# A change to a kernel

A Trainium2 kernel in raw Bass. Each change is traced through the code before it is run; then its result is given, and at the end why.

## The inputs

From the reference program:

~~~python
kernel_name = 'mk_adaln_d2_jaxref_r8_e86b7f'
~~~

The reference program's inputs, by name, type and shape:

~~~text
L0_attn_x: float32 [8, 1024, 128]
L0_attn_Wq: float32 [512, 128]
L0_attn_Wk: float32 [512, 128]
L0_attn_Wv: float32 [1024, 128]
L0_ffn_w_q: float32 [128, 2048]
L0_ffn_bn_gamma: float32 [2048]
L0_ffn_bn_beta: float32 [2048]
L0_ffn_keys: float32 [8, 32, 2, 128]
L0_ffn_down_embed: float32 [1024, 128]
L0_ffn_up_embed: float32 [1024, 128]
L0_c: float32 [8, 128]
L0_wmod: float32 [128, 768]
L1_attn_W_qkva: float32 [384, 128]
L1_attn_gamma: float32 [128]
L1_ffn_W_r: float32 [128, 128]
L1_ffn_W_k: float32 [128, 128]
L1_ffn_W_v: float32 [128, 128]
L1_ffn_mu_r: float32 [128]
L1_ffn_mu_k: float32 [128]
L1_c: float32 [8, 128]
L1_wmod: float32 [128, 768]
~~~

## The kernel

This version passes the check below. Parts that the changes do not touch are left out, as marked.

~~~python
from contextlib import ExitStack
import concourse.bass as bass
from concourse import mybir
P = 128
B, N, D = 8, 1024, 128
TB = N // P
TT = B * TB
H, R = 8, 64
G = 16
NK, TOPK = 32, 8
STEPS_LOOP = 79
LN_EPS, BN_EPS, NORM_EPS = 1e-5, 1e-5, 1e-12
# ... lines 13 to 18 left out
F16 = mybir.dt.float16
U16 = mybir.dt.uint16
U32 = mybir.dt.uint32
def spread(ap, axis, count):
    ap = ap.unsqueeze(axis)
    shape = list(ap.shape)
    shape[axis] = count
    return ap.broadcast_to(shape)
# ... lines 27 to 33 left out
def build_modulation(nc, tag, cT, wmod, small_ident, mod, last_gate, ones, banks):
    with ExitStack() as ctx:
        c_sb = ctx.enter_context(nc.sbuf_tensor(f"c_sb{tag}", [P, B], F32))
        w_sb = ctx.enter_context(nc.sbuf_tensor(f"wmod_sb{tag}", [P, 6 * D], F32))
        e_sb = ctx.enter_context(nc.sbuf_tensor(f"e_sb{tag}", [P, 3, B], F32))
        id_sb = ctx.enter_context(nc.sbuf_tensor(f"small_ident{tag}", [B, B], F32))
        pick = ctx.enter_context(nc.sbuf_tensor(f"pick{tag}", [B, B, P], F32))
        rows = ctx.enter_context(nc.sbuf_tensor(f"mod_rows{tag}", [B, 6 * D], F32))
# ... lines 42 to 50 left out
        steps = ctx.enter_context(nc.semaphore(f"mod_steps{tag}"))
        block = ctx.enter_context(nc.Block())
        def part(k):
            return slice(k * 384, (k + 1) * 384)
        @block.sync
        def _(sp):
            sp.dma_start(c_sb[:], cT).then_inc(loaded, 16)
            sp.dma_start(id_sb[:], small_ident).then_inc(loaded, 16)
            sp.dma_start(w_sb[:], wmod).then_inc(loaded, 16)
        @block.scalar
        def _(act):
            act.wait_ge(loaded, 48)
            nc.scalar.activation(e_sb[:, 0, :], c_sb[:], ACT.Exp, scale=-1.0).then_inc(exp_done, 1)
            for b in range(B):
                act.wait_ge(bank_full, 2 * b + 1)
                nc.scalar.activation(mod[:, 0:3, b, :], banks[b % 2][:, 0:384].rearrange("p (j d) -> p j d", j=3), ACT.Copy).then_inc(low_read, 1)
        @block.tensor
        def _(pe):
            pe.wait_ge(loaded, 48)
            pe.wait_ge(silu_ready, 1)
            for k in range(2):
                mm = nc.tensor.matmul(banks[0][0:B, k * 512:k * 512 + 384], e_sb[:, 1, :], w_sb[:, part(k)], start=True, stop=True)
            mm.then_inc(rows_full, 1)
            pe.wait_ge(rows_ready, 1)
            for b in range(B):
# ... lines 76 to 78 left out
                for k in range(2):
                    nc.tensor.matmul(banks[b % 2][:, k * 512:k * 512 + 384], pick[:, b, :], rows[:, part(k)], start=True, stop=True).then_inc(bank_full, 1)
        @block.vector
        def _(dve):
# ... lines 83 to 88 left out
            nc.vector.tensor_tensor(e_sb[:, 1, :], e_sb[:, 2, :], c_sb[:], ALU.mult).then_inc(silu_ready, 1)
# ... lines 90 to 109 left out
def build_attention(nc, x_dram, w_qk, wv, xt, mod, ident, ident_dram, half_neg, bank2, ring, obank, x_scratch):
    with ExitStack() as ctx:
        def sb(name, shape, dt=F32):
            return ctx.enter_context(nc.sbuf_tensor(name, shape, dt))
        def sem(name):
            return ctx.enter_context(nc.semaphore(name))
# ... lines 116 to 156 left out
        steps = sem("attn_steps")
        turns = sem("turns")
        primed = [hT_ready, lo_ready, v_ready, rows_maxed, neg_ready, *st_free, *o_read]
        def iteration_uses(b, h):
            g, last = b * H + h, b == B - 1
# ... lines 162 to 210 left out
        def _(sp):
            sp.dma_start(xt[:, 0:TB, :], x_dram[:, 0:TB, :]).then_inc(first_x_loaded, 16)
            sp.dma_start(w_qk_sb[:], w_qk).then_inc(w_loaded, 16)
            sp.dma_start(ident[:], ident_dram).then_inc(w_loaded, 16)
            sp.dma_start(wv_sb[:], wv).then_inc(w_loaded, 16)
            for b in range(1, B):
                sp.dma_start(xt[:, b * TB:(b + 1) * TB, :], x_dram[:, b * TB:(b + 1) * TB, :]).then_inc(x_loaded, 16)
            with sp.Fori(0, B) as b:
                sp.wait_ge(x_ready, b + 1)
                sp.dma_start(x_scratch[:, bass.ds(b * TB, TB), :], xt[:, bass.ds(b * TB, TB), :]).then_inc(x_stored, 16)
        @block.gpsimd
        def _(pool):
# ... lines 223 to 234 left out
            def body(b, first, last):
                for h in range(H):
                    g = b * H + h
                    for s in range(2 * TB):
# ... lines 239 to 242 left out
                        if not last and h == 4 and s == 1:
# ... lines 244 to 249 left out
        def _(act):
            def wait_full(b, at):
                act.wait_ge(ring_full[bank_of(at)], filled(b, at))
            def turned_h(b, ahead):
                for k in range(2):
                    at = located(b, "t", ahead, k)
                    wait_full(b, at)
                    nc.scalar.activation(hT[:, k * HALF:(k + 1) * HALF], ring[bank_of(at)][:], ACT.Copy).then_inc(hT_ready, 1)
            def q_and_k(b, h):
# ... lines 259 to 261 left out
                for k in range(2):
                    cols = slice(k * HALF, (k + 1) * HALF)
# ... lines 264 to 266 left out
                    nc.scalar.activation(q_hh[s][0:R, cols], bank[0:R, :], ACT.Copy).then_inc(hi_ready, 1)
                    nc.scalar.activation(k_hl[s][0:R, cols], bank[R:P, :], ACT.Copy).then_inc(hi_ready, 1)
                    nc.scalar.activation(q_hh[s][R:P, cols], bank[0:R, :], ACT.Copy).then_inc(hi_ready, 1)
            def v_out(b, h):
# ... lines 271 to 273 left out
                for k in range(2):
                    at = located(b, "v", h, k)
                    wait_full(b, at)
                    nc.scalar.activation(v_one[h % 2][:, 4 * k:4 * k + 4, 0:D], ring[bank_of(at)][:].rearrange("p (m d) -> p m d", m=4), ACT.Copy).then_inc(v_ready, 1)
            def negated_max(b, h):
                for k in range(2):
                    at = located(b, "r", h, k)
                    wait_full(b, at)
                    nc.scalar.activation(q_lm[h % 2][R:R + 1, k * HALF:(k + 1) * HALF], ring[bank_of(at)][0:1, :], ACT.Copy, scale=-1.0).then_inc(neg_ready, 1)
# ... lines 283 to 288 left out
            def body(b, first, last):
                for h in range(H):
                    more = not (last and h == H - 1)
                    for s in range(2 * TB):
# ... lines 293 to 297 left out
                        if s == 14 and h == H - 2 and not last:
                            turned_h(b, 1)
                    if not (last and h >= H - 2):
# ... lines 301 to 309 left out
        def _(dve):
# ... lines 311 to 318 left out
            def norm_step(link, n, src, dst, scale, shift, count, ready, before_dst=None):
                mean, total, var, rstd = (stats[:, j, :] for j in range(4))
                if n == 0:
                    nc.vector.sem_inc(turns, 1)
                    link(nc.vector.tensor_reduce(mean, src, AX.X, ALU.add))
                    link(nc.vector.tensor_scalar(mean, mean, 1.0 / D, None, ALU.mult))
                elif n == 1:
                    link(nc.vector.tensor_tensor(centred[:], src, spread(mean, 2, D), ALU.subtract))
                elif n == 2:
                    link(nc.vector.tensor_tensor(h_tok[:], centred[:], centred[:], ALU.mult))
                elif n == 3:
                    link(nc.vector.tensor_reduce(total, h_tok[:], AX.X, ALU.add))
                elif n == 4:
                    nc.vector.tensor_scalar(var, total, 1.0 / D, LN_EPS, ALU.mult, ALU.add).then_inc(var_ready, 1)
                elif n == 5:
                    dve.wait_ge(rstd_ready, count)
                    link(nc.vector.tensor_tensor(centred[:], centred[:], spread(rstd, 2, D), ALU.mult))
                elif n == 6:
                    link(nc.vector.tensor_tensor(centred[:], centred[:], scale, ALU.mult))
# ... lines 338 to 341 left out
            def tiles_of(b):
                return xt[:, bass.ds(b * TB, TB), :] if not isinstance(b, int) else xt[:, b * TB:(b + 1) * TB, :]
            def row(j, b):
                return spread(mod[:, j, bass.ds(b, 1), :].rearrange("p o d -> p (o d)"), 1, TB)
            def first_norm(link, n, b, count):
                norm_step(link, n, tiles_of(b), h_tok[:], row(1, b), row(0, b), count, h_ready)
            def second_norm(link, n, b, count):
                norm_step(link, n, tiles_of(b), tiles_of(b), row(4, b), row(3, b), count, h2_ready, (x_stored, 16 * b + 16))
            def q_and_k(b, h):
# ... lines 351 to 353 left out
                for k in range(2):
                    cols = slice(k * HALF, (k + 1) * HALF)
                    bank = ring[bank_of(located(b, "p", h, k))]
                    dve.wait_ge(hi_ready, 6 * g + 3 * k + 3)
                    nc.vector.tensor_tensor(q_lm[s][0:R, cols], bank[0:R, :], q_hh[s][0:R, cols].bitcast(F32), ALU.subtract).then_inc(lo_ready, 1)
                    nc.vector.tensor_tensor(k_hl[s][R:P, cols], bank[R:P, :], k_hl[s][0:R, cols].bitcast(F32), ALU.subtract).then_inc(lo_ready, 1)
# ... lines 360 to 372 left out
            def gather_output(link, g, h, half, j):
# ... lines 374 to 377 left out
                if h % H == 0:
                    out = nc.vector.tensor_scalar(acc[:, tile, :], o[:, 0:D], recip[:, tile:tile + 1], None, ALU.mult)
                else:
                    dve.wait_ge(o_read[j % 2], 2 * u + j // 2 + 1)
                    out = nc.vector.scalar_tensor_tensor(acc[:, tile, :], o[:, 0:D], recip[:, tile:tile + 1], acc[:, tile, :], ALU.mult, ALU.add)
                out.then_inc(o_read[j % 2], 1)
            def residual(link, b):
                for r in range(2):
                    dve.wait_ge(o_read[r], (b + 1) * (4 * H) + 1)
                link(nc.vector.tensor_tensor(acc[:], acc[:], row(2, b), ALU.mult))
                nc.vector.tensor_tensor(tiles_of(b), tiles_of(b), acc[:], ALU.add).then_inc(x_ready, 1)
                dve.wait_ge(x_ready, b + 1)
            def body(b, first, last, base):
                link = Chain(dve, steps, base)
                for h in range(H):
                    more = not (last and h == H - 1)
                    for s in range(2 * TB):
# ... lines 395 to 408 left out
                        if s >= 11 and h in (3, 4) and not last:
# ... lines 410 to 413 left out
                    if not (last and h >= H - 2):
                        q_and_k(b, h + 2)
                return link.n
            link = Chain(dve, steps, 0)
            dve.wait_ge(w_loaded, 48)
            link(nc.vector.tensor_copy(ident_r[:], ident[:]))
# ... lines 420 to 435 left out
            link = Chain(dve, steps, done)
# ... lines 437 to 443 left out
        def _(pe):
            pe.wait_ge(w_loaded, 48)
            pe.wait_ge(consts, 5)
            def take(b, at):
                if at >= 2:
                    sem_, count = released(b, at - 2)
                    pe.wait_ge(sem_, count + 1)
# ... lines 451 to 453 left out
            def turn_h(b, ahead):
                pe.wait_ge(h_ready, b + ahead + 1)
                for k in range(2):
                    at = located(b, "t", ahead, k)
                    bank = take(b, at)
                    for i in range(4):
                        mm = nc.tensor.transpose(bank[:, i * P:(i + 1) * P], h_tok[:, 4 * k + i, :], ident[:])
                    give(at, mm)
# ... lines 462 to 467 left out
            def v_of(b, h):
                for k in range(2):
                    at = located(b, "v", h, k)
                    bank = take(b, at)
                    for i in range(4):
                        t = 4 * k + i
                        mm = nc.tensor.matmul(bank[:, i * D:(i + 1) * D], hT[:, t * P:(t + 1) * P], wv_sb[:, h % H, :], start=True, stop=True)
                    give(at, mm)
# ... lines 476 to 483 left out
            def turn_max(b, h):
                pe.wait_ge(max_ready, b * H + h + 1)
                for k in range(2):
                    at = located(b, "r", h, k)
                    bank = take(b, at)
                    for i in range(4):
                        mm = nc.tensor.matmul(bank[0:1, i * P:(i + 1) * P], row_max[:, 4 * k + i:4 * k + i + 1], ident_r[:], start=True, stop=True)
                    give(at, mm)
            def scores(b, h, s):
# ... lines 493 to 498 left out
                keys, queries = slice(i * P, (i + 1) * P), slice(half * HALF, (half + 1) * HALF)
                nc.tensor.matmul(st[s % 4], k_hl[w][:, keys], q_hh[w][:, queries], start=True, stop=False)
                nc.tensor.matmul(st[s % 4], k_h1[w][:, keys], q_lm[w][:, queries], start=False, stop=True).then_inc(st_full[s % 4], 1)
            def products(g, h, half, i):
# ... lines 503 to 509 left out
                cols = slice(j * P, (j + 1) * P)
                for m in range(4 * (i % 2), 4 * (i % 2) + 4):
                    mm = nc.tensor.matmul(obank[j % 2][:, 0:D + 1], probs[:, half, m, cols], v_one[h % 2][:, m, :], start=(m == 0), stop=(m == TB - 1))
                if i % 2 == 1:
                    mm.then_inc(o_full[j % 2], 1)
            def body(b, first, last):
                for h in range(H):
                    more = not (last and h == H - 1)
                    for s in range(2 * TB):
# ... lines 519 to 528 left out
                        if s == 13 and h == H - 2 and not last:
                            turn_h(b, 1)
                    if not (last and h >= H - 2):
# ... lines 532 to 534 left out
            for i in range(TB):
                score_rows(0, 0, i)
            v_of(0, 0)
            turn_max(0, 0)
            q_and_k(0, 1, 0)
            batches(pe, body)
            for i in (6, 7):
                products(B * H - 1, H - 1, 0, i)
# ... lines 543 to 549 stand in the diff
            return ctx.enter_context(nc.sbuf_tensor(name, shape, dt))
        def sem(name):
            return ctx.enter_context(nc.semaphore(name))
        wq_sb = sb("pk_wq", [P, G, P])
        wqT = sb("pk_wqT", [P, G, D])
        keysT = sb("keysT", [P, G, NK])
        keys_s = sb("keys_scaled", [P, G, NK])
        gamma = sb("pk_gamma", [P, G])
# ... lines 558 to 564 left out
        experts_loaded = sem("pk_experts_loaded")
        consts_made = sem("pk_consts_made")
# ... lines 567 to 576 left out
        keys_ready = sem("pk_keys")
        bias_done = sem("pk_bias")
        tables_done = sem("pk_tables")
        steps = sem("pk_steps")
        block = ctx.enter_context(nc.Block())
        @block.sync
        def _(sp):
            for dst, src in ((wq_sb, "w_q"), (wqT, "w_qT"), (keysT, "keysT"), (gamma, "bn_gamma"), (beta, "bn_beta")):
# ... lines 585 to 598 stand in the diff
            nc.gpsimd.tensor_tensor(var[:, 2, :], var[:, 1, :], half_neg[:, 0:G], ALU.pow).then_inc(rstd_ready, 1)
        @block.vector
        def _(dve):
            link = Chain(dve, steps, 0)
            nc.vector.tensor_reduce(tile_sum[:], hc[:].rearrange("p t d -> p d t"), AX.X, ALU.add).then_inc(tile_sum_ready, 1)
            dve.wait_ge(sum_done, 1)
            nc.vector.tensor_scalar(mean_b[:], banks[0][:, 0:D], 1.0 / ntok, None, ALU.mult).then_inc(mean_ready, 1)
            dve.wait_ge(mean_ready, 1)
            for b in range(B):
                tiles = slice(b * TB, (b + 1) * TB)
                nc.vector.tensor_tensor(hc[:, tiles, :], hc[:, tiles, :], spread(mean_b[:], 1, TB), ALU.subtract).then_inc(hc_ready, 1)
            dve.wait_ge(sum_done, 2)
            link(nc.vector.tensor_scalar(mean_col[:], banks[1][:, 0:1], 1.0 / ntok, None, ALU.mult))
            dve.wait_ge(bias_done, 1)
            link(nc.vector.tensor_copy(sim_bias[:], wide[0:1, 512:1024]))
            dve.wait_ge(gram_done, 1)
            nc.vector.tensor_scalar(cov[:], banks[0][:, 0:D], 1.0 / ntok, None, ALU.mult).then_inc(cov_ready, 1)
            for k in range(4):
                groups = slice(4 * k, 4 * k + 4)
                dve.wait_ge(wc_full, k + 1)
                nc.vector.tensor_tensor(prod[:], banks[2 + k % 2][:].rearrange("p (g d) -> p g d", g=4), wqT[:, groups, :], ALU.mult).then_inc(wc_read, 1)
                dve.wait_ge(wc_read, k + 1)
                link(nc.vector.tensor_reduce(var[:, 0, groups], prod[:], AX.X, ALU.add))
            nc.vector.tensor_scalar(var[:, 1, :], var[:, 0, :], BN_EPS, None, ALU.add).then_inc(var_ready, 1)
            dve.wait_ge(rstd_ready, 1)
            link(nc.vector.tensor_tensor(var[:, 3, :], var[:, 2, :], gamma[:], ALU.mult))
# ... lines 625 to 631 stand in the diff
            nc.tensor.matmul(banks[0][:, 0:D], ones[:], tile_sum[:], start=True, stop=True).then_inc(sum_done, 1)
            nc.tensor.matmul(banks[1][:, 0:1], tile_sum[:], ones[:, 0:1], start=True, stop=True).then_inc(sum_done, 1)
            pe.wait_ge(loaded, 80)
            for g in range(G):
                mm = nc.tensor.matmul(wide[0:1, 512 + g * NK:512 + (g + 1) * NK], beta[:, g:g + 1], keysT[:, g, :], start=True, stop=True)
            mm.then_inc(bias_done, 1)
            pe.wait_ge(mean_ready, 1)
            for t in range(TT):
                if t % TB == 0:
                    pe.wait_ge(hc_ready, t // TB + 1)
                mm = nc.tensor.matmul(banks[0][:, 0:D], hc[:, t, :], hc[:, t, :], start=(t == 0), stop=(t == TT - 1))
            mm.then_inc(gram_done, 1)
            pe.wait_ge(cov_ready, 1)
            for k in range(4):
                if k >= 2:
                    pe.wait_ge(wc_read, k - 1)
                for g in range(4):
                    mm = nc.tensor.matmul(banks[2 + k % 2][:, g * D:(g + 1) * D], wq_sb[:, 4 * k + g, :], cov[:], start=True, stop=True)
                mm.then_inc(wc_full, 1)
            pe.wait_ge(keys_ready, 1)
            for g in range(G):
                mm = nc.tensor.matmul(wide[:, g * NK:(g + 1) * NK], wqT[:, g, :], keys_s[:, g, :], start=True, stop=True)
            mm.then_inc(tables_done, 1)
PAIRS = TT // 2
# ... lines 656 to 662 stand in the diff
        def sem(name):
            return ctx.enter_context(nc.semaphore(name))
        low_hot = sb("low_hot", [P, P, P], F16)
        hcT = sb("hcT", [P, 2 * P])
        hT = sb("pk_hT", [P, 2 * P])
        act_g = sb("act_g", [P, 8, 2 * P])
        z = sb("z", [P, 8, 2, P])
        sims = sb("sims", [P, 2, 2, H, NK])
        top = sb("top", [P, 2, 2 * H, TOPK])
        top_i = sb("top_i", [P, 2, 2 * H, TOPK], U16)
# ... lines 673 to 679 stand in the diff
        expd = sb("expd", [P, 2 * H, TOPK])
# ... lines 681 to 688 stand in the diff
        turns = sem("ex_turns")
        apart = sem("ex_apart")
        steps = sem("ex_steps")
        turned_h = sem("ex_turned_h")
        hT_ready = sem("ex_hT")
        sims_full = sem("ex_sims_full")
        sims_read = sem("ex_sims_read")
        less_max = sem("ex_less_max")
# ... lines 697 to 699 left out
        weights_ready = sem("ex_weights")
        turned = sem("ex_turned")
        ids_ready = sem("ex_ids")
        coarse_ready = sem("ex_coarse")
        fine_ready = sem("ex_fine")
        hots_ready = sem("ex_hots")
        g_full = sem("ex_g_full")
        g_ready = sem("ex_g_ready")
        w_full = sem("ex_w_full")
        z_ready = sem("ex_z")
        out_full = sem("ex_out_full")
        out_read = sem("ex_out_read")
        sim_bank = [banks[2], banks[3]]
        turn_bank, h_bank = banks[0], banks[1]
        block = ctx.enter_context(nc.Block())
        @block.sync
        def _(sp):
            sp.dma_start(x2[:], x_scratch).then_inc(x_back, 16)
            sp.wait_ge(x_back, 16)
        @block.scalar
        def _(act):
            def front(u):
                act.wait_ge(turned_h, u + 1)
                nc.scalar.activation(hcT[:], h_bank[:, 0:2 * P], ACT.Copy).then_inc(hT_ready, 1)
                nc.scalar.activation(hT[:], h_bank[:, 0:2 * P], ACT.Identity, bias=mean_col[:]).then_inc(hT_ready, 1)
                for q in range(2):
                    act.wait_ge(sims_full, 2 * u + q + 1)
                    nc.scalar.activation(sims[:, q].rearrange("p s h k -> p (s h k)"), sim_bank[q][:], ACT.Copy).then_inc(sims_read, 1)
            def exponentials(u):
                act.wait_ge(less_max, u + 1)
                nc.scalar.activation(expd[:], expd[:], ACT.Exp).then_inc(exp_done, 1)
                act.wait_ge(split_ready, u + 1)
                nc.scalar.activation(to_turn[:, 0:2, :], chosen_u[:, 1:3, :], ACT.Copy).then_inc(cast_done, 1)
# ... lines 733 to 740 stand in the diff
                    nc.scalar.activation(act_g[:, 4 * k:4 * k + 4, :], wide[k][:].rearrange("p (e t) -> p e t", e=4),
                                         ACT.Gelu_apprx_tanh).then_inc(g_ready, 1)
            def back(u):
                act.wait_ge(out_full, u + 1)
                nc.scalar.activation(hc[:, bass.ds(2 * u, 2), :], turn_bank[:, 0:256].rearrange("p (q d) -> p q d", q=2), ACT.Copy, scale=1.0 / W_SCALE).then_inc(out_read, 1)
            nc.scalar.sem_inc(out_read, 1)
            front(0)
            exponentials(0)
# ... lines 749 to 763 left out
        def _(dve):
            x_top, y_top = top[:, 0], top[:, 1]
            x_id, y_id = (top_i[:, s].rearrange("p g k -> p k g") for s in range(2))
            def front(u, base):
                link = Chain(dve, steps, base)
                dve.wait_ge(sims_read, 2 * u + 2)
                nc.vector.sem_inc(apart, 1)
                for q in range(2):
                    for s in range(2):
                        for h in range(H):
                            last = nc.vector.max(top[:, s, q * H + h, :], sims[:, q, s, h, :])
                link(last)
                nc.vector.sem_inc(apart, 1)
                for q in range(2):
                    for s in range(2):
                        for h in range(H):
                            nc.vector.max_index(top_i[:, s, q * H + h, :], top[:, s, q * H + h, :], sims[:, q, s, h, :])
                nc.vector.tensor_tensor(cand[:, :, 0:8], spread(x_top[:, :, 0], 2, 8), y_top, ALU.add)
                nc.vector.tensor_tensor(cand[:, :, 8:12], spread(x_top[:, :, 1], 2, 4), y_top[:, :, 0:4], ALU.add)
                nc.vector.tensor_tensor(cand[:, :, 12:16].rearrange("p g (a b) -> p g a b", a=2), spread(x_top[:, :, 2:4], 3, 2), spread(y_top[:, :, 0:2], 2, 2), ALU.add)
                link(nc.vector.tensor_tensor(cand[:, :, 16:20], x_top[:, :, 4:8], spread(y_top[:, :, 0], 2, 4), ALU.add))
                nc.vector.sem_inc(apart, 1)
                for g in range(2 * H):
                    nc.vector.max(best[:, g, :], cand[:, g, :])
                for at, a, n in ((0, 0, 8), (8, 1, 4), (12, 2, 2), (14, 3, 2)):
                    nc.vector.scalar_tensor_tensor(slot_ids[:, at:at + n, :], spread(x_id[:, a, :], 1, n), float(NK), y_id[:, 0:n, :], ALU.mult, ALU.add)
                link(nc.vector.scalar_tensor_tensor(slot_ids[:, 16:20, :], x_id[:, 4:8, :], float(NK), spread(y_id[:, 0, :], 1, 4), ALU.mult, ALU.add))
# ... lines 791 to 801 stand in the diff
                link.n += 1
                link(nc.vector.tensor_tensor(hot[:, 0:10], hot[:, 0:10], hot[:, 10:20], ALU.add))
                nc.vector.reciprocal(tot[:, 1, :], tot[:, 0, :]).then_inc(steps, 1)
                link.n += 1
                link(nc.vector.tensor_tensor(hot[:, 0:5], hot[:, 0:5], hot[:, 5:10], ALU.add))
                link(nc.vector.tensor_tensor(hot[:, 0:2], hot[:, 0:2], hot[:, 2:4], ALU.add))
                link(nc.vector.tensor_tensor(hot[:, 0], hot[:, 0], hot[:, 1], ALU.add))
                link(nc.vector.tensor_tensor(chosen_u[:, 0, :], hot[:, 0], hot[:, 4], ALU.add))
# ... lines 810 to 844 stand in the diff
                base = u * n_all + n_front
                n = one_hots(u, base)
                assert n == STEPS_HOTS, n
                assert front(u + 1, base + n) == n_front
                weigh(u)
            one_hots(PAIRS - 1, (PAIRS - 1) * n_all + n_front)
            weigh(PAIRS - 1)
        @block.tensor
        def _(pe):
            def front(u):
                for q in range(2):
                    src = hc[:, 2 * u + q, :] if isinstance(u, int) else hc_stage[:, q, :]
                    mm = nc.tensor.transpose(h_bank[:, q * P:(q + 1) * P], src, ident[:])
                mm.then_inc(turned_h, 1)
# ... lines 859 to 861 left out
                for q in range(2):
                    nc.tensor.matmul(sim_bank[q][:], hcT[:, q * P:(q + 1) * P], w_eff[:], start=True, stop=False)
                    nc.tensor.matmul(sim_bank[q][:], ones[0:1, :], sim_bias[:], start=False, stop=True).then_inc(sims_full, 1)
            def activations(u):
                pe.wait_ge(hT_ready, 2 * u + 2)
                for k in range(2):
                    for e in range(4):
                        col = (4 * k + e) * P
                        mm = nc.tensor.matmul(wide[k][:, e * 2 * P:(e + 1) * 2 * P], downT[:, col:col + P], hT[:], start=True, stop=True)
                    mm.then_inc(g_full, 1)
            def turn(u):
                pe.wait_ge(weights_ready, u + 1)
                pe.wait_ge(cast_done, u + 1)
                if not (isinstance(u, int) and u == 0):
                    pe.wait_ge(out_read, u)
                for s in range(3):
                    mm = nc.tensor.transpose(turn_bank[:, s * P:(s + 1) * P], to_turn[:, s, :], ident[:])
                mm.then_inc(turned, 1)
            def expert_weights(u):
# ... lines 881 to 897 stand in the diff
                    for e in range(8):
                        mm = nc.tensor.matmul(turn_bank[:, q * D:(q + 1) * D], z[:, e, q, :], up[:, e, :], start=(e == 0), stop=(e == 7))
                mm.then_inc(out_full, 1)
            front(0)
            turn(0)
            activations(0)
            front(1)
            with pe.Fori(0, PAIRS - 2) as u:
                expert_weights(u)
                turn(u + 1)
                pe.wait_ge(z_ready, 4 * u + 4)
# ... lines 909 to 919 left out
        def _(pool):
            with pool.Fori(1, PAIRS - 1) as u:
                pool.wait_ge(turned_h, u + 1)
                nc.gpsimd.sem_inc(turns, 1)
                nc.gpsimd.tensor_copy(hc_stage[:], hc[:, bass.ds(2 * u + 2, 2), :]).then_inc(stage_ready, 1)
STEPS_SECOND = 16
def build_second_layer(nc, a, xt, hc, gate0, mod, gate1, ident, half_neg, ring, obank, wide, out):
    with ExitStack() as ctx:
        def sb(name, shape, dt=F32):
            return ctx.enter_context(nc.sbuf_tensor(name, shape, dt))
        def sem(name):
            return ctx.enter_context(nc.semaphore(name))
# ... lines 932 to 956 left out
        steps = sem("l1_steps")
# ... lines 958 to 972 left out
        weights_ready = sem("l1_weights")
# ... lines 974 to 987 left out
        def half(k):
            return slice(k * HALF, (k + 1) * HALF)
        @block.sync
        def _(sp):
            sp.dma_start(w_qkva[:], a["w_qkva"]).then_inc(loaded, 16)
            sp.dma_start(w_rkv[:], a["w_rkv"]).then_inc(loaded, 16)
            sp.dma_start(cols[:, 0:3], a["cols"]).then_inc(loaded, 16)
            with sp.Fori(0, B) as b:
                sp.wait_ge(x_ready, b + 1)
                sp.dma_start(out[:, bass.ds(b * TB, TB), :], xt[:, bass.ds(b * TB, TB), :]).then_inc(stored, 16)
            sp.wait_ge(stored, 16 * B)
        @block.gpsimd
        def _(pool):
            def add_experts(b):
                tiles = bass.ds(b * TB, TB)
                gate = spread(gate0[:, bass.ds(b, 1), :].rearrange("p o d -> p (o d)"), 1, TB)
                nc.gpsimd.tensor_tensor(hc[:, tiles, :], hc[:, tiles, :], gate, ALU.mult).then_inc(experts_scaled, 1)
                pool.wait_ge(experts_scaled, b + 1)
                nc.gpsimd.tensor_tensor(xt[:, tiles, :], xt[:, tiles, :], hc[:, tiles, :], ALU.add).then_inc(experts_added, 1)
# ... lines 1007 to 1025 left out
        def _(act):
# ... lines 1027 to 1029 left out
            def shifted_h(b):
                for k in range(2):
                    act.wait_ge(mix_turned, 2 * b + k + 1)
                    nc.scalar.activation(shifted[:, 1 + k * HALF:1 + (k + 1) * HALF], mix_banks[k][:], ACT.Identity,
                                         bias=mod_col[:, 0:1], scale=mod_col[:, 1:2]).then_inc(shifted_ready, 1)
            def scan_inputs(b):
                for k in range(2):
                    act.wait_ge(scan_turned, 2 * b + k + 1)
                    nc.scalar.activation(xnT[:, half(k)], ring[0][:], ACT.Copy, scale=cols[:, 3:4]).then_inc(xnT_ready, 1)
# ... lines 1039 to 1063 left out
        def _(dve):
            def tiles_of(t, b):
                return t[:, bass.ds(b * TB, TB), :]
            def row(m, b):
                return spread(m[:, bass.ds(b, 1), :].rearrange("p o d -> p (o d)"), 1, TB)
            def centre(link, which, b):
                c, st, src = centred[which], stats[which], tiles_of(xt, b)
                nc.vector.sem_inc(apart, 1)
                link(nc.vector.tensor_reduce(st[:, 0, :], src, AX.X, ALU.add))
                link(nc.vector.tensor_scalar(st[:, 0, :], st[:, 0, :], 1.0 / D, None, ALU.mult))
                nc.vector.tensor_tensor(c[:], src, spread(st[:, 0, :], 2, D), ALU.subtract).then_inc(centred_ready[which], 1)
            def variance(link, which, b):
# ... lines 1076 to 1079 left out
                nc.vector.tensor_scalar(st[:, 2, :], st[:, 1, :], 1.0 / D, LN_EPS, ALU.mult, ALU.add).then_inc(var_ready, 1)
            def centre_mix(link, b):
                nc.vector.tensor_copy(mod_col[:], mod_cols[:, bass.ds(b, 1), :].rearrange("p o c -> p (o c)")).then_inc(steps, 1)
                link.n += 1
                centre(link, "mix", b)
            def mix_h(b):
                dve.wait_ge(rstd_ready, 3 * b + 3)
                nc.vector.tensor_tensor(h_tok["mix"][:], centred["mix"][:], spread(stats["mix"][:, 3, :], 2, D), ALU.mult).then_inc(mix_h_ready, 1)
            def scan_h(link, b):
                c, h = centred["scan"], h_tok["scan"]
                dve.wait_ge(rstd_ready, 3 * b + 1)
                link(nc.vector.tensor_tensor(c[:], c[:], spread(stats["scan"][:, 3, :], 2, D), ALU.mult))
                link(nc.vector.tensor_tensor(c[:], c[:], row(mod[:, 1], b), ALU.mult))
                link(nc.vector.tensor_tensor(h[:], c[:], row(mod[:, 0], b), ALU.add))
                link(nc.vector.tensor_tensor(c[:], h[:], h[:], ALU.mult))
                nc.vector.tensor_reduce(norms[:, 0, :], c[:], AX.X, ALU.add).then_inc(var_ready, 1)
            def unit_h(link, b):
# ... lines 1097 to 1100 left out
                nc.vector.tensor_tensor(h[:], h[:], spread(norms[:, 3, :], 2, D), ALU.mult).then_inc(scan_h_ready, 1)
            def scan(link, b):
                for k in range(2):
                    dve.wait_ge(decay_ready, 2 * b + k + 1)
                    link(nc.vector.tensor_tensor_scan(scanned[:, half(k)], decay[:, half(k)], wide[1][:, half(k)], 0.0 if k == 0 else scanned[:, HALF - 1:HALF], ALU.mult, ALU.add))
                    nc.vector.tensor_tensor(y[:, half(k)], scanned[:, half(k)], wide[0][:, half(k)], ALU.mult).then_inc(y_ready, 1)
            def add_back(b, which, full, banks, gate, read):
                for k in range(2):
                    tiles = slice(4 * k, 4 * k + 4)
                    dve.wait_ge(full, 2 * b + k + 1)
                    nc.vector.tensor_tensor(centred[which][:, tiles, :], banks[k][:].rearrange("p (t d) -> p t d", t=4), row(gate, b)[:, tiles, :], ALU.mult).then_inc(read, 1)
                dve.wait_ge(read, 2 * b + 2)
                return nc.vector.tensor_tensor(tiles_of(xt, b), tiles_of(xt, b), centred[which][:], ALU.add)
            def scan_out(link, b):
                link(add_back(b, "scan", y_back, [ring[0], ring[0]], mod[:, 2], y_read))
            def gated_v(b):
                for k in range(2):
                    dve.wait_ge(v_full, 2 * b + k + 1)
                    nc.vector.tensor_tensor(rgate[:, half(k)], rgate[:, half(k)], mix_banks[k][:], ALU.mult).then_inc(rv_ready, 1)
# ... lines 1120 to 1125 left out
            nc.vector.tensor_scalar(cols[:, 3:4], cols[:, 0:1], float(D) ** 0.5, None, ALU.mult).then_inc(consts, 1)
            for i in range(2):
                nc.vector.tensor_scalar(w_now[:, i], w_rkv[:, i], cols[:, 1 + i:2 + i], None, ALU.mult).then_inc(weights_ready, 1)
            dve.wait_ge(weights_ready, 2)
            nc.vector.tensor_tensor(w_prev[:], w_rkv[:, 0:2], w_now[:], ALU.subtract).then_inc(weights_ready, 1)
# ... lines 1131 to 1134 left out
            link = Chain(dve, steps, 0)
# ... lines 1136 to 1143 left out
            with dve.Fori(1, B) as b:
                link = Chain(dve, steps, done + (b - 1) * STEPS_SECOND)
# ... lines 1146 to 1158 left out
            link = Chain(dve, steps, done + (B - 1) * STEPS_SECOND)
# ... lines 1160 to 1165 left out
        def _(pe):
            def turn(bank, src, tiles):
                for i, t in enumerate(tiles):
                    mm = nc.tensor.transpose(bank[:, i * P:(i + 1) * P], src(t), ident[:])
                return mm
# ... lines 1171 to 1180 left out
            def scan_products(b):
                for k in range(2):
# ... lines 1183 to 1185 left out
                    for j, bank in ((1, wide[1][:, half(k)]), (0, wide[0][:, half(k)]), (2, obank[0][:])):
                        mm = nc.tensor.matmul(bank, w_qkva[:, j * D:(j + 1) * D], xnT[:, half(k)], start=True, stop=True)
                    mm.then_inc(qkva_full, 1)
# ... lines 1189 to 1213 left out
            for n, bank in enumerate([ring[0], ring[1], obank[0], obank[1]]):
                for i in range(4):
                    mm = nc.tensor.transpose(bank[:, i * P:(i + 1) * P], mod[:, 3 + i % 2, 2 * n + i // 2, :], ident[:])
                mm.then_inc(mod_turned, 1)
            pe.wait_ge(loaded, 48)
            pe.wait_ge(mod_cols_ready, 4)
            pe.wait_ge(weights_ready, 3)
# ... lines 1221 to 1235 left out
def build(nc, args, out):
    with ExitStack() as ctx:
        def sb(name, shape, dt=F32):
            return ctx.enter_context(nc.sbuf_tensor(name, shape, dt))
        bank2 = [ctx.enter_context(nc.psum_tensor(f"bank2_{i}", [P, N], F32)) for i in range(2)]
        ring = [ctx.enter_context(nc.psum_tensor(f"ring{i}", [P, 512], F32)) for i in range(2)]
        obank = [ctx.enter_context(nc.psum_tensor(f"obank{i}", [P, 512], F32)) for i in range(2)]
        xt = sb("xt", [P, TT, D])
        gate0 = sb("gate0", [P, B, D])
        ident = sb("ident_sb", [P, P])
        ones = sb("ones", [P, P])
        half_neg = sb("half_neg", [P, TT])
        w_eff = sb("w_eff", [P, G * NK])
        sim_bias = sb("sim_bias", [1, G * NK])
        mean_col = sb("mean_col", [P, 1])
        banks = ring + obank
        with nc.sbuf_tensor("mod0", [P, 5, B, D], F32) as mod:
            build_modulation(nc, 0, args["c0"], args["wmod0"], args["ident"][0:B, 0:B], mod, gate0, ones, bank2)
            build_attention(nc, args["x"], args["w_qk"], args["wv"], xt, mod, ident, args["ident"], half_neg,
                            bank2, ring, obank, out)
        x2 = ctx.enter_context(nc.sbuf_tensor("x2", [P, TT, D], F32))
# ... lines 1257 to 1272 stand in the diff
        build_second_layer(nc, args, x2, xt, gate0, mod, gate1, ident, half_neg, ring, obank, bank2, out)
def kernel(**inputs):
    import numpy as np
    import concourse.bacc as bacc
    from concourse import mybir
    from concourse.bass_utils import run_bass_kernel_spmd as run
    a = {k: np.asarray(v) for k, v in inputs.items()}
    lay = {
        "x": a["L0_attn_x"].reshape(64, 128, 128).transpose(1, 0, 2),
        "w_qk": np.concatenate([a["L0_attn_Wq"].reshape(8, 64, 128), a["L0_attn_Wk"].reshape(8, 64, 128)], axis=1).transpose(2, 0, 1),
# ... lines 1283 to 1287 left out
        "w_qkva": a["L1_attn_W_qkva"].T,
        "w_rkv": np.stack([a["L1_ffn_W_r"].T, a["L1_ffn_W_k"].T, a["L1_ffn_W_v"].T], axis=1),
        "cols": np.stack([a["L1_attn_gamma"], a["L1_ffn_mu_r"], a["L1_ffn_mu_k"]], axis=1),
        "w_q": a["L0_ffn_w_q"].reshape(128, 16, 128),
        "w_qT": a["L0_ffn_w_q"].reshape(128, 16, 128).transpose(2, 1, 0),
        "keysT": a["L0_ffn_keys"].transpose(3, 2, 0, 1).reshape(128, 16, 32),
        "bn_gamma": a["L0_ffn_bn_gamma"].reshape(16, 128).T,
        "bn_beta": a["L0_ffn_bn_beta"].reshape(16, 128).T,
# ... lines 1296 to 1302 stand in the diff
    arrays, args = {}, {}
    for name, v in lay.items():
        v = np.ascontiguousarray(v)
        arrays[f"in_{name}"] = v
        args[name] = nc.dram_tensor(f"in_{name}", v.shape, mybir.dt.from_np(v.dtype), kind="ExternalInput").ap()
    out = nc.dram_tensor("out_x", (128, 64, 128), mybir.dt.float32, kind="ExternalOutput").ap()
    build(nc, args, out)
    r = run(nc, [arrays], core_ids=[0])
    return r.results[0]["out_x"].transpose(1, 0, 2).reshape(8, 1024, 128)
~~~

## The check

Each version is built for the chip and then run in the instruction-level simulator with its race detector on. The run must end, and the outputs must be finite and agree with the reference within bounds. A version can fail by a data race, a semaphore race, a deadlock, NaN or inf, wrong values, a read of memory that it has not written, or a refusal by the build. The simulator fills memory that was never written with NaN and refuses most reads of bytes that still belong to an earlier tile. The race detector takes semaphore waits and drains, with what follows from them, as order. Queue order serves between TensorE's matmuls and transposes, except in the row-tile case below; on another engine it does not order a compute instruction's write after an earlier compute instruction's read, whatever the distance. It also counts as data races, when nothing orders them, two engines on one PSUM bank and 32-partition quadrant, reads included; two matmuls from different row tiles of one tiling mode into one bank and quadrant; and two Pool instructions in which different Q7 cores both read or both write the same 16 partitions, the cores being counted from each operand's start partition. A wait on an engine's compute instruction covers its earlier compute instructions. Most reads of SBUF or PSUM bytes last written under another tensor's name are refused, padding included.

## Change 1, to the kernel above

~~~diff
--- before.py
+++ after.py
@@ -543,7 +543,7 @@
             for i in range(TB):
                 products(B * H - 1, H - 1, 1, i)
 def build_product_key_table(nc, a, hc, ones, half_neg, ident, banks, wide, w_eff, sim_bias, mean_col,
-                            expert_loads, count, half_mask, low_iota, high_iota, slot_iota, mask_w):
+                            expert_loads, count, low_iota, high_iota, slot_iota):
     ntok = TT * P
     with ExitStack() as ctx:
         def sb(name, shape, dt=F32):
@@ -585,14 +585,13 @@
                 sp.dma_start(dst[:], a[src]).then_inc(loaded, 16)
             for dst, src in expert_loads:
                 sp.dma_start(dst[:], a[src]).then_inc(experts_loaded, 16)
-            sp.wait_ge(experts_loaded, 64)
+            sp.wait_ge(experts_loaded, 48)
         @block.scalar
         def _(act):
-            act.wait_ge(experts_loaded, 64)
+            act.wait_ge(experts_loaded, 48)
             nc.scalar.activation(low_iota[:], count[:], ACT.Copy).then_inc(consts_made, 1)
-            nc.scalar.activation(high_iota[:], spread(count[:, 0:8], 2, 2), ACT.Copy).then_inc(consts_made, 1)
+            nc.scalar.activation(high_iota[:], count[:, 0:8], ACT.Copy).then_inc(consts_made, 1)
             nc.scalar.activation(slot_iota[:], spread(count[:, 0:SLOTS], 2, P), ACT.Copy).then_inc(consts_made, 1)
-            nc.scalar.activation(mask_w[:], half_mask[:], ACT.Copy, scale=W_SCALE).then_inc(consts_made, 1)
         @block.gpsimd
         def _(pool):
             pool.wait_ge(var_ready, 1)
@@ -625,7 +624,7 @@
             nc.vector.tensor_tensor(keys_s[:], keysT[:], spread(var[:, 3, :], 2, NK), ALU.mult).then_inc(keys_ready, 1)
             dve.wait_ge(tables_done, 1)
             link(nc.vector.tensor_copy(w_eff[:], wide[:, 0:512]))
-            dve.wait_ge(consts_made, 4)
+            dve.wait_ge(consts_made, 3)
         @block.tensor
         def _(pe):
             pe.wait_ge(tile_sum_ready, 1)
@@ -656,7 +655,7 @@
 STEPS_HOTS = 1
 SLOTS = 20
 W_SCALE = 32768.0
-def build_experts(nc, x2, x_scratch, hc, ident, ones, banks, wide, w_eff, sim_bias, mean_col, low_iota, high_iota, slot_iota, mask_w, downT, up):
+def build_experts(nc, x2, x_scratch, hc, ident, ones, banks, wide, w_eff, sim_bias, mean_col, low_iota, high_iota, slot_iota, downT, up):
     with ExitStack() as ctx:
         def sb(name, shape, dt=F32):
             return ctx.enter_context(nc.sbuf_tensor(name, shape, dt))
@@ -673,7 +672,7 @@
         cand = sb("cand", [P, 2 * H, SLOTS])
         slot_ids = sb("slot_ids", [P, SLOTS, 2 * H], F16)
         best = sb("best", [P, 2 * H, TOPK])
-        best_i = sb("best_i", [P, TOPK, 2 * H], U16)
+        best_i = sb("best_i", [P, 2, TOPK, H], U16)
         hot = sb("hot", [P, SLOTS, P], F16)
         chosen_u = sb("chosen_u", [P, 3, P], U32)
         to_turn = sb("to_turn", [P, 3, P])
@@ -681,8 +680,8 @@
         tot = sb("tot", [P, 2, 2 * H])
         ids = sb("ids", [P, 2, P, 2], F16)
         parts = sb("parts", [P, 2, P, 2], F16)
-        high_hot = sb("high_hot", [P, P, 8, 2], F16)
-        value_hot = sb("value_hot", [P, P, 2, 16], F16)
+        high_hot = sb("high_hot", [P, P, 8], F16)
+        value_hot = sb("value_hot", [P, P, 2, 8], F16)
         hc_stage = sb("hc_stage", [P, 2, D])
         stage_ready = sem("ex_stage")
         x_back = sem("ex_x_back")
@@ -733,8 +732,7 @@
             def turned_ids(u):
                 act.wait_ge(turned, u + 1)
                 nc.scalar.activation(ids[:], spread(turn_bank[:, 0:256].rearrange("p (s t) -> p s t", s=2), 3, 2), ACT.Copy).then_inc(ids_ready, 1)
-                for q in range(2):
-                    nc.scalar.activation(parts[:, 0, :, q], turn_bank[:, 256:384], ACT.Copy, scale=mask_w[:, q:q + 1]).then_inc(coarse_ready, 1)
+                nc.scalar.activation(parts[:, 0], spread(turn_bank[:, 256:384], 2, 2), ACT.Copy, scale=W_SCALE).then_inc(coarse_ready, 1)
             def activations(u):
                 for k in range(2):
                     act.wait_ge(g_full, 2 * u + k + 1)
@@ -791,11 +789,11 @@
                 nc.vector.tensor_tensor(expd[:], best[:], spread(best[:, :, 0], 2, TOPK), ALU.subtract).then_inc(less_max, 1)
                 nc.vector.sem_inc(apart, 1)
                 for g in range(2 * H):
-                    last = nc.vector.max_index(best_i[:, :, g], best[:, g, :], cand[:, g, :])
+                    last = nc.vector.max_index(best_i[:, g // H, :, g % H], best[:, g, :], cand[:, g, :])
                 link(last)
-                link(nc.vector.tensor_tensor(hot[:], spread(best_i[:].rearrange("p k g -> p (k g)"), 1, SLOTS), slot_iota[:], ALU.is_equal))
-                hot4 = hot[:].rearrange("p s (k g) -> p s k g", k=TOPK)
-                link(nc.vector.tensor_tensor(hot4, hot4, spread(slot_ids[:], 2, TOPK), ALU.mult))
+                link(nc.vector.tensor_tensor(hot[:], spread(best_i[:].rearrange("p q k h -> p (q k h)"), 1, SLOTS), slot_iota[:], ALU.is_equal))
+                hot4 = hot[:].rearrange("p s (q k h) -> p (s q) k h", q=2, k=TOPK)
+                link(nc.vector.tensor_tensor(hot4, hot4, spread(slot_ids[:].rearrange("p s (q h) -> p (s q) h", q=2), 2, TOPK), ALU.mult))
                 dve.wait_ge(exp_done, u + 1)
                 nc.vector.sem_inc(apart, 1)
                 nc.vector.tensor_reduce(tot[:, 0, :], expd[:], AX.X, ALU.add).then_inc(steps, 1)
@@ -810,35 +808,34 @@
                 nc.vector.tensor_scalar(chosen_u[:, 1, :], chosen_u[:, 0, :], 127, None, ALU.bitwise_and).then_inc(steps, 1)
                 link.n += 1
                 nc.vector.tensor_scalar(chosen_u[:, 2, :], chosen_u[:, 0, :], 7, None, ALU.logical_shift_right).then_inc(split_ready, 1)
-                nc.vector.tensor_tensor(to_turn[:, 2, :].rearrange("p (k g) -> p g k", g=2 * H), expd[:],
-                                        spread(tot[:, 1, :], 2, TOPK), ALU.mult).then_inc(weights_ready, 1)
+                nc.vector.tensor_tensor(to_turn[:, 2, :].rearrange("p (q k h) -> p q h k", q=2, k=TOPK), expd[:].rearrange("p (q h) k -> p q h k", q=2),
+                                        spread(tot[:, 1, :].rearrange("p (q h) -> p q h", q=2), 3, TOPK), ALU.mult).then_inc(weights_ready, 1)
                 return link.n
             def one_hots(u, base):
                 link = Chain(dve, steps, base)
                 dve.wait_ge(ids_ready, u + 1)
                 nc.vector.tensor_tensor(low_hot[:].rearrange("p t (m j) -> p t m j", j=2), spread(ids[:, 0], 2, P // 2),
                                         spread(low_iota[:].rearrange("p (m j) -> p m j", j=2), 1, P), ALU.is_equal).then_inc(hots_ready, 1)
-                nc.vector.tensor_tensor(high_hot[:], spread(ids[:, 1], 2, 8), spread(high_iota[:], 1, P), ALU.is_equal).then_inc(steps, 1)
+                nc.vector.tensor_tensor(high_hot[:].rearrange("p t (m j) -> p t m j", j=2), spread(ids[:, 1], 2, 4),
+                                        spread(high_iota[:].rearrange("p (m j) -> p m j", j=2), 1, P), ALU.is_equal).then_inc(steps, 1)
                 link.n += 1
-                dve.wait_ge(coarse_ready, 2 * u + 2)
-                for q in range(2):
-                    nc.vector.scalar_tensor_tensor(parts[:, 1, :, q], turn_bank[:, 256:384], mask_w[:, q:q + 1], parts[:, 0, :, q],
-                                                   ALU.mult, ALU.subtract).then_inc(fine_ready, 1)
-                dve.wait_ge(fine_ready, 2 * u + 2)
+                dve.wait_ge(coarse_ready, u + 1)
+                nc.vector.scalar_tensor_tensor(parts[:, 1], spread(turn_bank[:, 256:384], 2, 2), W_SCALE, parts[:, 0], ALU.mult, ALU.subtract).then_inc(fine_ready, 1)
+                dve.wait_ge(fine_ready, u + 1)
                 dve.wait_ge(steps, base + link.n)
                 for part in range(2):
-                    last = nc.vector.tensor_tensor(value_hot[:, :, part, :].rearrange("p t (e q) -> p t e q", q=2), high_hot[:],
-                                                   spread(parts[:, part], 2, 8), ALU.mult)
+                    last = nc.vector.tensor_tensor(value_hot[:, :, part, :].rearrange("p t (m j) -> p t m j", j=2),
+                                                   high_hot[:].rearrange("p t (m j) -> p t m j", j=2), spread(parts[:, part], 2, 4), ALU.mult)
                 last.then_inc(hots_ready, 1)
                 return link.n
             def weigh(u):
                 dve.wait_ge(g_ready, 2 * u + 2)
-                for k in range(4):
-                    dve.wait_ge(w_full, 4 * u + k + 1)
-                    tok = slice(32 * k, 32 * k + 32)
-                    w = wide[k // 2][:, 512 * (k % 2):512 * (k % 2) + 512].rearrange("p (t e q) -> p q e t", q=2, e=8)
-                    nc.vector.tensor_tensor(z[:, :, :, tok].rearrange("p e q t -> p q e t"), w,
-                                            act_g[:].rearrange("p e (q t) -> p q e t", q=2)[:, :, :, tok], ALU.mult).then_inc(z_ready, 1)
+                for k in range(2):
+                    tok = slice(64 * k, 64 * k + 64)
+                    dve.wait_ge(w_full, 4 * u + 2 * k + 2)
+                    for q in range(2):
+                        w = wide[q][:, 512 * k:512 * k + 512].rearrange("p (t e) -> p e t", e=8)
+                        nc.vector.tensor_tensor(z[:, :, q, tok], w, act_g[:, :, q * P + 64 * k:q * P + 64 * k + 64], ALU.mult).then_inc(z_ready, 1)
             n_front = front(0, 0)
             n_all = n_front + STEPS_HOTS
             with dve.Fori(0, PAIRS - 1) as u:
@@ -881,17 +878,18 @@
                 pe.wait_ge(hots_ready, 2 * u + 2)
                 pe.wait_ge(g_ready, 2 * u + 2)
                 for t in range(P):
-                    col = 512 * (t // 32 % 2) + 16 * (t % 32)
                     for part in range(2):
-                        mm = nc.tensor.matmul(wide[t // 64][:, col:col + 16], low_hot[:, t, :], value_hot[:, t, part, :],
-                                              start=(part == 0), stop=(part == 1))
-                    if t % 32 == 31:
-                        mm.then_inc(w_full, 1)
+                        for q in range(2):
+                            rows = slice(64 * q, 64 * q + 64)
+                            mm = nc.tensor.matmul(wide[q][:, 8 * t:8 * t + 8], low_hot[rows, t, :], value_hot[rows, t, part, :],
+                                                  start=(part == 0), stop=(part == 1))
+                            if t % 64 == 63 and part == 1:
+                                mm.then_inc(w_full, 1)
             def combine(u):
                 pe.wait_ge(z_ready, 4 * u + 4)
                 if not (isinstance(u, int) and u == PAIRS - 1):
-                    pe.wait_ge(coarse_ready, 2 * u + 4)
-                    pe.wait_ge(fine_ready, 2 * u + 4)
+                    pe.wait_ge(coarse_ready, u + 2)
+                    pe.wait_ge(fine_ready, u + 2)
                 else:
                     pe.wait_ge(out_read, u + 1)
                 for q in range(2):
@@ -1257,16 +1255,15 @@
         with ExitStack() as experts:
             def ex(name, shape, dt=F32):
                 return experts.enter_context(nc.sbuf_tensor(name, shape, dt))
-            count, half_mask = ex("count", [P, P]), ex("half_mask", [P, 2])
+            count = ex("count", [P, P])
             low_iota = ex("low_iota", [P, P], F16)
-            high_iota = ex("high_iota", [P, 8, 2], F16)
+            high_iota = ex("high_iota", [P, 8], F16)
             slot_iota = ex("slot_iota", [P, SLOTS, P], F16)
-            mask_w = ex("mask_w", [P, 2])
             downT, up = ex("downT", [P, 8 * D]), ex("up", [P, 8, D])
-            loads = ((count, "count"), (half_mask, "half_mask"), (downT, "downT"), (up, "up"))
+            loads = ((count, "count"), (downT, "downT"), (up, "up"))
             build_product_key_table(nc, args, xt, ones, half_neg, ident, banks, bank2[0], w_eff, sim_bias, mean_col,
-                                    loads, count, half_mask, low_iota, high_iota, slot_iota, mask_w)
-            build_experts(nc, x2, out, xt, ident, ones, banks, bank2, w_eff, sim_bias, mean_col, low_iota, high_iota, slot_iota, mask_w, downT, up)
+                                    loads, count, low_iota, high_iota, slot_iota)
+            build_experts(nc, x2, out, xt, ident, ones, banks, bank2, w_eff, sim_bias, mean_col, low_iota, high_iota, slot_iota, downT, up)
         mod = sb("mod1", [P, 5, B, D])
         gate1 = sb("gate1", [P, B, D])
         build_modulation(nc, 1, args["c1"], args["wmod1"], args["ident"][0:B, 0:B], mod, gate1, None, bank2)
@@ -1296,7 +1293,6 @@
         "downT": a["L0_ffn_down_embed"].T,
         "up": a["L0_ffn_up_embed"].reshape(8, 128, 128).transpose(1, 0, 2),
         "count": np.broadcast_to(np.arange(128, dtype=np.float32), (128, 128)),
-        "half_mask": np.tile(np.kron(np.eye(2, dtype=np.float32), np.ones((8, 1), np.float32)), (8, 1)),
         "ident": np.eye(128, dtype=np.float32),
     }
     nc = bacc.Bacc("TRN2", target_bir_lowering=False, num_devices=1)
~~~

### Trace

1. The hunks in order.
- Table builder: `half_mask` and `mask_w` leave; `experts_loaded` drops from 64 to 48; `consts_made` drops from 4 to 3; `high_iota` becomes `[P, 8]`.
- Experts buffers: `best_i` becomes `[P, 2, TOPK, H]`, `high_hot` `[P, P, 8]`, `value_hot` `[P, P, 2, 8]`.
- ACT `turned_ids`: two masked copies become one, so `coarse_ready` gains 1 per trip.
- DVE `front`: slots are ordered (q k h) instead of (k g).
- DVE `one_hots`: one fine part per trip. DVE `weigh`: two k by two q.
- PE `expert_weights`: K=64 matmuls on `rows`, token pair member q into `wide[q]`; `combine` has new counts.
- `build` and the host layout lose the mask.

2. Constants. `loads` now has three entries, each with `.then_inc(experts_loaded, 16)`, which gives 48. ACT makes `low_iota`, `high_iota` and `slot_iota`, three increments, and DVE waits `consts_made, 3`. `count[:, 0:8]` is `[P, 8]`, matching `high_iota`. No printed line still names `mask_w` or `half_mask`. SBUF use only shrinks: `high_hot` goes from 4096 to 2048 bytes per partition, `value_hot` from 8192 to 4096.

3. Slot order. Is the (q k h) order the same everywhere? `max_index` for g=0 writes `best_i[:, 0, :, 0]`, for g=9 `best_i[:, 1, :, 1]`, for g=15 `best_i[:, 1, :, 7]`; flat position is 64q+8k+h. `slot_iota` is constant along the last axis, so the comparison is indifferent to this order.

`hot4` merges s (step 128) with q (step 64, count 2): one dim of 40, step 64, which is exact. `slot_ids` merges s (step 16) with q (step 8): 40 by 8, then `spread(..., 2, TOPK)` gives `[P, 40, 8, 8]`, the k axis repeated. Both operands agree, and `slot_ids` was filled with g = q*H+h.

The weights are `to_turn[:, 2, :]` viewed as p q h k (steps 64, 1, 8), `expd` as p q h k, and `tot` as `[P, 2, 8]` spread to `[P, 2, 8, 8]`. Position 64q+8k+h gets expd of group 8q+h, rank k. The ids come from `chosen_u[:, 0, :]`, the sum of `hot` at the same positions, so ids and weights match after transposition: partitions 0-63 are q=0 and 64-127 are q=1.

4. ACT and DVE parts. `spread(turn_bank[:, 256:384], 2, 2)` is `[P, 128, 2]`, the shape of `parts[:, 0]`. Scale 32768 times a softmax weight of at most about 1 stays below the fp16 maximum. DVE's `scalar_tensor_tensor` has one PSUM input and one SBUF input, which respects the one-PSUM-tensor limit for VectorE in the Trainium skill's PSUM page.

Can ACT and DVE read bank `turn_bank` together? DVE's read follows `dve.wait_ge(coarse_ready, u + 1)`; that copy is ACT's last read of this bank in `turned_ids`. For u=0 the wait is 1, after one copy; for u=31 (PAIRS is 32) it is 32. The later ACT read in `back` follows `out_full`, and `combine(u)` first waits `fine_ready, u + 2`, so DVE has finished trip u+1's read. The old 2u+4 was two increments times u+2; the new count is equivalent. `combine(31)` takes the `out_read` branch, as before.

Could ACT overwrite `parts[:, 0]` for u+1 while DVE still multiplies for u? ACT waits `turned, u + 2`; PE's `turn(u+1)` waits `weights_ready, u + 2`, which `front(u+1)` posts after `one_hots(u)` on DVE. That wait covers the multiplication.

5. One-hots. `ids[:, 1]` is `[P, P, 2]`, spread to `[P, P, 4, 2]`; `high_iota` as (4, 2) spread over P has the same shape; `high_hot` splits 8 into 4 by 2. Element 2m+j compares with iota 2m+j, and both j copies of the id are equal. `value_hot` uses `parts` spread the same way. The read of `high_hot` follows `dve.wait_ge(steps, base + link.n)` with link.n = 1, equal to `STEPS_HOTS`. `hots_ready` is still 2 per trip: `low_hot`, then the last part. The next trip's writes are behind `weigh`'s w_full wait, thus behind PE's reads.

6. PE loop, t=0: part 0 q 0 writes `wide[0][:, 0:8]` start, part 0 q 1 writes `wide[1][:, 0:8]` start, then part 1 accumulates into each. Do the interleaved starts clear each other? They lie in different tensors and banks; the clear covers a 2 KiB bank only. At t=63 the columns are 504-511; t=64 begins at 512, the next bank; t=127 ends at 1023. No 8-column output crosses a bank, and within a bank each group closes before the next starts.

7. Row tiles. Rows 0-63 and 64-127 are two row tiles of the same mode, which must not share a bank. q=0 writes only `wide[0]`, q=1 only `wide[1]`, so no bank sees both. Full-height `activations` matmuls also use these banks: before, PE waits `g_ready, 2 * u + 2`, following ACT's reads of completed results; after, it waits `z_ready, 4 * u + 4` in the loop. Operands start at partition 0 or 64 on both sides, which is an allowed tile row, both fp16.

8. `w_full`. Increments per trip: t=63 q0, t=63 q1, t=127 q0, t=127 q1. `weigh` waits 4u+2 then 4u+4; u=0: 2, 4; u=16: 66, 68; last: 126, 128. Could t=63 q0 and t=127 q0 meet the first wait with q1 still running? The Trainium skill's TensorE page states that MATMULs are strict FIFO in start and end, across packed tiles too, so the second increment is q1's. Whether the detector credits that across row tiles for increments is a residual doubt; the check's exception concerns ordering of memory between row tiles.

At k=0 DVE reads the first bank of each `wide` while PE fills the second banks: disjoint banks. At k=1 PE is finished with them.

9. `weigh` values. w is `[P, 8, 64]` from (t e); `act_g[:, :, q*128+64k : +64]` and `z[:, :, q, tok]` have that shape. Tokens 0-63 and 64-127 of both q are covered, and four `z_ready` increments per trip keep 4u+4. `combine` reads `z[:, e, q, :]`, all written.

PE lines 909-919 and ACT lines 749-763 are left out, so trip ordering there rests on the printed waits and equivalent counts.

10. Weighing: shapes, slot order and every printed count are consistent. The riskiest new access is the pair of row tiles running together; the destination `wide[q]` closes it, and in-order matmul completion closes the shared `w_full`. The forecast is a pass, with the semaphore counting or ordering across row tiles as the main remaining risk.

Verdict before the run: it passes the check (chance of passing: 77 in 100).

### Result

The version passed the check. It also gave the right result on a Trainium2 chip.

## Why change 1 passed

A near version failed with a data race:

~~~text
PsumBankConflict: PSUM bank conflict (core 0): PE WRITE(bank2_0) and the earlier PE WRITE(bank2_0) both use PSUM bank 0, partitions 0-31, and nothing orders them: the earlier instruction is PE instruction #8540 and engine PE is only synchronized with PE instructions through #8535. PSUM collision: two Tensor Engine matmuls from different row tiles (stationary operands at SBUF partitions 0 and 64, tiling mode 64x128) write the same PSUM bank quadrant (partitions 0-127 and 0-127) without ordering. The PE array runs different row tiles of one tiling mode concurrently; on trn2 this is NRT error 1004 (PSUM_COLLISION) at 4 or more fp32 columns per matmul and silently wrong sums at 1-2 columns.
[cut]
~~~

From that version to this one:

~~~diff
--- before.py
+++ after.py
@@ -831,10 +831,10 @@
             def weigh(u):
                 dve.wait_ge(g_ready, 2 * u + 2)
-                for k in range(4):
-                    dve.wait_ge(w_full, 4 * u + k + 1)
-                    tok = slice(32 * k, 32 * k + 32)
-                    w = wide[k // 2][:, 512 * (k % 2):512 * (k % 2) + 512].rearrange("p (t q e) -> p q e t", q=2, e=8)
-                    nc.vector.tensor_tensor(z[:, :, :, tok].rearrange("p e q t -> p q e t"), w,
-                                            act_g[:].rearrange("p e (q t) -> p q e t", q=2)[:, :, :, tok], ALU.mult).then_inc(z_ready, 1)
+                for k in range(2):
+                    tok = slice(64 * k, 64 * k + 64)
+                    dve.wait_ge(w_full, 4 * u + 2 * k + 2)
+                    for q in range(2):
+                        w = wide[q][:, 512 * k:512 * k + 512].rearrange("p (t e) -> p e t", e=8)
+                        nc.vector.tensor_tensor(z[:, :, q, tok], w, act_g[:, :, q * P + 64 * k:q * P + 64 * k + 64], ALU.mult).then_inc(z_ready, 1)
             n_front = front(0, 0)
             n_all = n_front + STEPS_HOTS
@@ -879,12 +879,11 @@
                 pe.wait_ge(g_ready, 2 * u + 2)
                 for t in range(P):
-                    col = 512 * (t // 32 % 2) + 16 * (t % 32)
                     for part in range(2):
                         for q in range(2):
-                            rows, out = slice(64 * q, 64 * q + 64), slice(col + 8 * q, col + 8 * q + 8)
-                            mm = nc.tensor.matmul(wide[t // 64][:, out], low_hot[rows, t, :], value_hot[rows, t, part, :],
+                            rows = slice(64 * q, 64 * q + 64)
+                            mm = nc.tensor.matmul(wide[q][:, 8 * t:8 * t + 8], low_hot[rows, t, :], value_hot[rows, t, part, :],
                                                   start=(part == 0), stop=(part == 1))
-                    if t % 32 == 31:
-                        mm.then_inc(w_full, 1)
+                            if t % 64 == 63 and part == 1:
+                                mm.then_inc(w_full, 1)
             def combine(u):
                 pe.wait_ge(z_ready, 4 * u + 4)
~~~

The easiest place to break is `expert_weights`. Each token now issues K=64 matmuls from `rows` 0–63 and 64–127, two row tiles of one tiling mode, with no wait between them. The PSUM page says different row tiles may not access one bank at the same time, and TensorE queue order does not help there.

The line that keeps it right is `nc.tensor.matmul(wide[q][:, 8 * t:8 * t + 8], ...)`. Member q=0 writes only `wide[0]` and q=1 only `wide[1]`, so the two row tiles never share a bank.

The near version wrote `wide[t // 64][:, out]`, with `out` at `col + 8 * q`. At t=0 the members took columns 0–7 and 8–15 of `bank2_0` bank 0. The message names that bank and stationary operands at partitions 0 and 64. Disjoint columns do not help: the rule is per bank and quadrant, and 8 columns fall in the message's error-1004 range.

By the PSUM page, q=1's `start=True` would also clear q=0's written bits before its part 1. The message does not show that second harm (not run separately).

The `weigh` hunk follows the new layout: `w_full` rises by 4 per trip, and the waits `4 * u + 2 * k + 2` take 2 and then 4 on trip 0.

The trace in hindsight. Step 7 decided it: "q=0 writes only `wide[0]`, q=1 only `wide[1]`", the same rule the near version broke. Step 6 also closed the clearing of bits between the two open groups. Recounted: `high_hot` 4096 to 2048 bytes, `value_hot` 8192 to 4096, t=63 at columns 504–511, `w_full` waits 126 and 128 on the last trip, `coarse_ready` 32 at u=31.

The pass settles step 8's doubt about the shared `w_full` across row tiles in the checker, and the chip gave the right result. Trip ordering in steps 7 and 9 rested partly on the left-out lines 909–919 and 749–763.

To carry over. When a change splits a matmul's contraction rows at partitions 0 and 64, check that the two row tiles write different PSUM banks or quadrants, or that a wait or an explicit drain orders them; disjoint columns of one bank and quadrant are not enough, and neither is TensorE queue order.
